# A change to a kernel

A Trainium2 kernel in raw Bass. Each change is traced through the code before it is run; then its result is given, and at the end why.

## The inputs

The reference program's inputs, by name, type and shape:

~~~text
L0_attn_x: float32 [4, 1024, 128]
L0_attn_c_attn_w: float32 [384, 128]
L0_attn_c_attn_b: float32 [384]
L0_attn_q2l_w: float32 [32, 8]
L0_attn_q2l_b: float32 [32]
L0_attn_kv2l_w: float32 [32, 8]
L0_attn_kv2l_b: float32 [32]
L0_attn_l2o_w: float32 [8, 32]
L0_attn_l2o_b: float32 [8]
L0_attn_wqk_w: float32 [32, 32]
L0_attn_wqk_b: float32 [32]
L0_attn_cproj_w: float32 [128, 128]
L0_attn_cproj_b: float32 [128]
L0_ffn_router_w: float32 [8, 128]
L0_ffn_w1: float32 [8, 128, 256]
L0_ffn_w2: float32 [8, 256, 128]
L0_c: float32 [4, 128]
L0_wmod: float32 [128, 768]
L1_attn_norm_w: float32 [128]
L1_attn_W1: float32 [128, 128]
L1_attn_W2: float32 [128, 128]
L1_attn_Wlast: float32 [128, 128]
L1_attn_conv_w: float32 [128, 3]
L1_attn_conv_b: float32 [128]
L1_attn_A: float32 [64]
L1_attn_Bw: float32 [64, 128]
L1_attn_Bb: float32 [64]
L1_attn_Cw: float32 [128, 64]
L1_attn_Cb: float32 [128]
L1_attn_Dw: float32 [128, 128]
L1_attn_Db: float32 [128]
L1_attn_dw: float32 [64, 128]
L1_attn_db: float32 [64]
L1_ffn_gate_weight: float32 [8, 128]
L1_ffn_W1: float32 [8, 128, 512]
L1_ffn_b1: float32 [8, 512]
L1_ffn_W2: float32 [8, 512, 128]
L1_ffn_b2: float32 [8, 128]
L1_ffn_Ws1: float32 [128, 512]
L1_ffn_bs1: float32 [512]
L1_ffn_Ws2: float32 [512, 128]
L1_ffn_bs2: float32 [128]
L1_c: float32 [4, 128]
L1_wmod: float32 [128, 768]
L2_attn_W_qkv: float32 [128, 3072]
L2_attn_W_out: float32 [1024, 128]
L2_ffn_W_fc: float32 [512, 128]
L2_ffn_W_proj: float32 [128, 512]
L2_c: float32 [4, 128]
L2_wmod: float32 [128, 768]
L3_attn_Wq: float32 [1024, 128]
L3_attn_Wk: float32 [256, 128]
L3_attn_Wv: float32 [256, 128]
L3_attn_Wo: float32 [128, 1024]
L3_ffn_weight: float32 [128, 128]
L3_ffn_aux_weight1: float32 [128, 128]
L3_ffn_aux_weight2: float32 [128, 128]
L3_ffn_bias: float32 [128]
L3_c: float32 [4, 128]
L3_wmod: float32 [128, 768]
~~~

## The kernel

This version passes the check below. Parts that the changes do not touch are left out, as marked.

~~~python
from contextlib import ExitStack
import numpy as np
import concourse.bass as bass
from concourse import mybir
F32, BF16, I32, U32, F32R = (mybir.dt.float32, mybir.dt.bfloat16, mybir.dt.int32, mybir.dt.uint32,
                             mybir.dt.float32r)
ALU, ACT, AX = mybir.AluOpType, mybir.ActivationFunctionType, mybir.AxisListType.X
ds = bass.ds
P = 128
B, T, C = 4, 1024, 128
NT = T // P
NTILES = B * NT
CHUNK = 512
NCH = T // CHUNK
# ... lines 15 to 19 left out
EXPERTS = 8
# ... lines 21 to 42 left out
def wait_apart(eng, sem, value):
    eng.wait_ge(sem, value)
    eng.sem_inc(APART["sem"], 1)
LN_SEMS = "ln_stats ln_aggr ln_eps ln_rstd ln_xn ln_tr hT_ready"
def open_ln(nc, ctx, t, tag):
    open_sb(nc, ctx, t, **{
        "ln_st" + tag: ([P, NT, 6], F32), "ln_mv" + tag: ([P, NT, 2], F32), "ln_ve" + tag: ([P, NT], F32),
        "ln_rs" + tag: ([P, NT], F32), "xn" + tag: ([P, NT, C], F32)})
    for n in ("ln_st", "ln_mv", "ln_ve", "ln_rs", "xn"):
# ... lines 52 to 63 left out
def ln_vector_scale(nc, dve, t, b):
    dve.wait_ge(t.ln_rstd, b + 1)
    for j in range(NT):
        nc.vector.tensor_scalar(t.xn[:, j, :], t.x[:, ds(b * NT + j, 1), :], t.ln_mv[:, j, 0:1],
# ... lines 68 to 73 left out
def ln_tensor_transpose(nc, pe, t, b):
    for j in range(NT):
        if j % 4 == 0:
            pe.wait_ge(t.ln_xn, b * NT + (j + 4))
        mm = nc.tensor.transpose(t.ps_t[j // 4][:, (j % 4) * P:(j % 4 + 1) * P], t.xn[:, j, :], t.ident[:, :])
        if j % 4 == 3:
            mm.then_inc(t.ln_tr, 1)
def ln_vector_modulate(nc, dve, t, b, layer, scale, shift, hT):
    for c in range(NCH):
        dve.wait_ge(t.ln_tr, b * NCH + (c + 1))
        nc.vector.tensor_scalar(hT[c], t.ps_t[c][:, :], t.modT[:, ds(b + (layer * 6 + scale) * B, 1)],
                                t.modT[:, ds(b + (layer * 6 + shift) * B, 1)], ALU.mult, ALU.add)\
            .then_inc(t.hT_ready, 1)
def setup(nc, t, dram, weights):
    with ExitStack() as ctx:
# ... lines 89 to 93 left out
        with nc.Block() as block:
# ... lines 95 to 105 left out
            def _(pool):
                nc.gpsimd.memset(t.minus_half[:, :], -0.5).then_inc(t.id_zero, 1)
                nc.gpsimd.memset(t.ones[:, :], 1.0).then_inc(t.id_zero, 1)
                for m in (t.ident, t.tri):
                    nc.gpsimd.memset(m[:, :], 0.0).then_inc(t.id_zero, 1)
                pool.wait_ge(t.id_zero, 4)
                nc.gpsimd.affine_select(out=t.ident[:, :], in_=t.ident[:, :], compare_op=ALU.not_equal, fill=1.0, base=0,
# ... lines 113 to 120 left out
            def _(pe):
                pe.wait_ge(t.sil_done, 1)
                pe.wait_ge(t.wmod_loaded, 16)
                for l in range(LAYERS):
                    for j in range(6):
                        at = (l * 6 + j) * B
                        mm = nc.tensor.matmul(t.ps_o[0][:, at:at + B], t.wmod[:, l, j * C:(j + 1) * C],
# ... lines 128 to 130 left out
                for n in range(LAYERS * B):
# ... lines 132 to 134 left out
                    ps = t.ps_t[n % 2]
                    for i, j in enumerate((GA, GB) + ((SA, CA) if l == 1 else ())):
# ... lines 137 to 140 left out
            def _(dve):
# ... lines 142 to 146 left out
                for l in range(LAYERS):
                    for j in range(6):
                        at = (l * 6 + j) * B
                        nc.vector.tensor_scalar(t.modT[:, at:at + B], t.ps_o[0][:, at:at + B],
                                                1.0 if j in (CA, CB) else 0.0, None, ALU.add).then_inc(t.mod_done, 1)
                for n in range(LAYERS * B):
                    l, b = n // B, n % B
                    ps = t.ps_t[n % 2]
# ... lines 155 to 166 left out
                            .then_inc(t.mod_done, 1)
                    dve.wait_ge(t.abs_done, n + 1)
                    nc.vector.scalar_tensor_tensor(out=t.gate_rows[:, n, :], in0=t.g_abs[:, :], scalar=0.25,
                                                   in1=t.g_sign[:, :], op0=ALU.max, op1=ALU.mult)\
                        .then_inc(t.rows_done, 1)
# ... lines 172 to 183 stand in the diff
    chunks_of = [[c for c, (j, _, _) in enumerate(chunks) if j == i] for i in range(NT)]
    NQ = len(chunks)
    turns = [(i, k, min(2, i + 1 - k)) for i in range(NT) for k in range(0, i + 1, 2)]
    turns_of = [[c for c, (j, _, _) in enumerate(turns) if j == i] for i in range(NT)]
# ... lines 188 to 193 stand in the diff
            "hT" + tag: ([P, T], F32), "wbuf" + tag: ([P, 3 * C], F32),
            "qT" + tag: ([P, 2, T], F32), "kT" + tag: ([P, 2, T], F32), "vv" + tag: ([P, 2, NT, C], F32),
            "sc" + tag: ([P, SLOTS, H, T], F32), "pT" + tag: ([P, 2, NT * H, 2 * P], F32),
            "oT" + tag: ([P, groups * T], F32), "mask" + tag: ([P, CHUNK], F32),
            "low" + tag: ([P, SLOTS * H], F32), "low0" + tag: ([P, SLOTS * H], F32),
            "rsum" + tag: ([P, SLOTS * H], F32), "rinv" + tag: ([P, SLOTS * H], F32),
            "att_out" + tag: ([P, C], F32), "table_in" + tag: ([P, 1], F32)})
        for n in "hT wbuf qT kT vv sc pT oT mask low low0 rsum rinv att_out table_in".split():
            t[n] = t[n + tag]
        open_sems(nc, ctx, t, f"att{layer}_", LN_SEMS + " w_here unit_done kq_read v_read table_here mask_zero mask_here "
# ... lines 204 to 211 stand in the diff
            else:
                pe.wait_ge(t.kq_read, KQ_READ[u])
        def units_at(n, s):
            return [(n, kind, c) for kind, c in UNITS_OF[n] if UNIT_AT[kind, c] == s]
        def last_unit(n):
# ... lines 217 to 222 stand in the diff
            return slice(h * D, (h + 1) * D)
        def over_batches(start, group, finish, eng):
            start()
            for b in range(B):
                next_b = b + 1 if b + 1 < B else None
                for g in range(groups):
                    group(b * groups + g, g, g % 2, g == 0, g == groups - 1, next_b if g >= groups - 2 else None)
                finish(b, next_b)
        with nc.Block() as block:
            @block.sync
            def _(sp):
                sp.sem_inc(t.unit_done, 1)
                for n in range(B * groups):
                    sp.wait_ge(t.unit_done, (MADE[last_unit(n - 1)] if n else 0) + 1)
                    sp.dma_start(t.wbuf[:, :], w_dram[n % groups, :, :]).then_inc(t.w_here, 16)
# ... lines 238 to 247 left out
            def _(pe):
                def unit(u, ps):
                    n, kind, c = u
                    if kind == "v":
                        for j in range(4):
                            mm = nc.tensor.matmul(ps[:, j * C:(j + 1) * C], t.hT[:, c * CHUNK + j * P:c * CHUNK + (j + 1) * P],
                                                  t.wbuf[:, 2 * C:3 * C], start=True, stop=True)
                    else:
                        w = 0 if kind == "q" else C
                        mm = nc.tensor.matmul(ps, t.wbuf[:, w:w + C], t.hT[:, c * CHUNK:(c + 1) * CHUNK],
                                              start=True, stop=True)
                    mm.then_inc(t.unit_done, 1)
                def unit_ahead(u, next_b):
                    n, kind, c = u
                    if (kind, c) == UNITS_OF[n][0]:
# ... lines 263 to 270 stand in the diff
                        await_unit_read(pe, (n, "q", i // 4))
                    pe.wait_ge(t.ev_done, n * (2 * NQ) + (2 * c - 2 + EV0))
                    for h in range(H):
                        mm = nc.tensor.matmul(SCORES[c % 2][h][:, 0:k1 - k0], t.qT[half(h), side, i * P:(i + 1) * P],
                                              t.kT[half(h), kv_side(n), k0:k1], start=True, stop=True)
                    mm.then_inc(t.qk_done, 1)
                def turn(n, c):
# ... lines 278 to 292 stand in the diff
                    for k in range(K):
                        q0 = 0 if k < K - 1 else P
                        for h in range(H):
                            mm = nc.tensor.matmul(VALUES[half(h), q0:2 * P], t.vv[:, kv_side(n), k, half(h)],
# ... lines 297 to 309 stand in the diff
                    wait_apart(pe, t.hT_ready, NCH)
                    pe.wait_ge(t.w_here, 16)
                    for k, (u, ps) in enumerate(first_units()):
                        if k >= 4:
                            await_unit_read(pe, ORDER[k - 4])
                        unit(u, ps)
                    for kind in "qv":
                        await_unit_read(pe, (0, kind, 1))
                    for i in range(3):
                        scores(0, chunks_of[i][0], 0)
                def group(n, g, side, first, last, next_b):
                    more = not last or next_b is not None
                    for s in range(NT):
                        tr = turns_of[s]
                        m, i = at(n, s + 3)
                        qk = chunks_of[i] if s + 3 < NT or more else []
# ... lines 326 to 333 stand in the diff
                            unit_ahead(u, next_b if last else None)
                        for c in tr[2:4]:
                            turn(n, c)
                        for c in qk:
                            scores(m, c, qk_side)
                        if s % 2 and s >= 3:
                            values(n, (s - 3) // 2)
                        elif s == 1 and not first:
                            values(n - 1, PAIRS - 1)
                def finish(b, next_b):
                    n = b * groups + (groups - 1)
# ... lines 345 to 352 stand in the diff
                        for q in range(groups):
                            mm = nc.tensor.matmul(t.ps_o[i % 2][:, 0:C], t.oT[:, q * T + i * P:q * T + (i + 1) * P],
                                                  t.w_out[layer][:, q, :], start=(q == 0), stop=(q == groups - 1))
                        mm.then_inc(t.out_done, 1)
                over_batches(start, group, finish, pe)
            @block.vector
            def _(dve):
                def evacuate(n, c):
                    i, k0, k1 = chunks[c]
                    wait_apart(dve, t.qk_done, n * NQ + (c + 1))
                    if k0:
                        wait_apart(dve, t.ev_done, n * (2 * NQ) + (2 * c + EV0))
# ... lines 365 to 384 left out
                def take_output(n, g, j):
                    dve.wait_ge(t.pv_done, n * PAIRS + (j + 1 + PV0))
                    nc.vector.tensor_copy(t.oT[:, ds(g * T + j * 2 * P, 2 * P)], VALUES[:, 0:2 * P]).then_inc(t.o_done, 1)
                def unit(u, ps):
                    n, kind, c = u
                    if kind == "v":
                        dve.wait_ge(t.unit_done, MADE[u] + 1)
                        nc.vector.tensor_copy(t.vv[:, kv_side(n), 4 * c:4 * c + 4, :], ps.rearrange("p (j c) -> p j c", c=C))\
# ... lines 393 to 399 stand in the diff
                def residual(b, i):
                    dve.wait_ge(t.out_done, b * NT + (i + 1))
                    nc.vector.tensor_tensor(t.att_out[:, :], t.ps_o[i % 2][:, 0:C], t.gate_rows[:, ds(b + layer * B, 1), 0:C],
                                            ALU.mult).then_inc(t.scaled_done, 1)
                    dve.wait_ge(t.scaled_done, b * NT + (i + 1 + SC0))
# ... lines 405 to 407 left out
                def start():
                    dve.sem_inc(t.ev_done, EV0)
                    dve.sem_inc(t.o_done, O0)
                    dve.sem_inc(t.pv_done, PV0)
                    dve.sem_inc(t.scaled_done, SC0)
                    ln_vector_normalise(nc, dve, t, 0)
                    ln_vector_modulate(nc, dve, t, 0, layer, CA, SA,
                                       [t.hT[:, c * CHUNK:(c + 1) * CHUNK] for c in range(NCH)])
                    for u, ps in first_units():
                        unit(u, ps)
# ... lines 418 to 421 left out
                def group(n, g, side, first, last, next_b):
                    more = not last or next_b is not None
                    for s in range(NT):
# ... lines 425 to 427 left out
                            row_scale(*at(n, s + 1))
                        if s % 2 == 0 and (s >= 4 or not first):
                            take_output(*((n, g, (s - 4) // 2) if s >= 4 else (n - 1, g - 1, (s + 4) // 2)))
                        if last and next_b is not None and s < 2:
                            norm_ahead(next_b, s)
# ... lines 433 to 439 stand in the diff
                            if s == 1:
                                ln_vector_stats(nc, t, next_b)
                            elif s == 2:
                                ln_vector_aggregate(nc, dve, t, next_b)
                            elif s == 4:
                                ln_vector_scale(nc, dve, t, next_b)
                def finish(b, next_b):
                    n = b * groups + (groups - 1)
                    take_output(n, groups - 1, PAIRS - 2)
                    take_output(n, groups - 1, PAIRS - 1)
# ... lines 450 to 453 left out
            def _(act):
                def exponential(n, i, h):
                    r, w = (i % SLOTS) * H + h, (i + 1) * P
                    act.wait_ge(t.ev_done, n * (2 * NQ) + (2 * chunks_of[i][-1] + h + 1 + EV0))
                    nc.scalar.activation(t.sc[:, i % SLOTS, h, 0:w], t.sc[:, i % SLOTS, h, 0:w], ACT.Exp,
                                         bias=t.low[:, r:r + 1], scale=-1.0, accum_out=t.rsum[:, r:r + 1])\
                        .then_inc(t.exp_done, 1)
                def copy(n, c):
                    i, k, m = turns[c]
# ... lines 463 to 469 stand in the diff
                    cols = slice(c * CHUNK, (c + 1) * CHUNK)
                    if kind != "v":
                        act.wait_ge(t.unit_done, MADE[u] + 1)
                    if kind == "q":
                        nc.scalar.mul(t.qT[:, n % 2, cols], ps, -D ** -0.5).then_inc(t.kq_read, 1)
# ... lines 475 to 481 stand in the diff
                    for i in range(2):
                        for h in range(H):
                            exponential(0, i, h)
                def group(n, g, side, first, last, next_b):
                    more = not last or next_b is not None
                    for s in range(NT):
                        tr = turns_of[s]
                        m, i = at(n, s + 2)
                        exp = s + 2 < NT or more
                        for c in tr[0:2]:
                            copy(n, c)
                        if exp:
                            exponential(m, i, 0)
                        for c in tr[2:4]:
                            copy(n, c)
# ... lines 497 to 503 stand in the diff
COMPOSING = "ca_w ca_b bd_q bd_kv bd_o rot qlb kvlb_col l2ob cprojT cpb_rows"
LQ, LRQ, LK, LRK, LV = range(5)
def compose_latent(nc, t):
    H = 4
    with ExitStack() as ctx:
        open_sb(nc, ctx, t, rep=([P, H + 1, P], F32))
        open_sems(nc, ctx, t, "lat_", "products_done rep_done bias_done rot_done sums_done const_ready")
        with nc.Block() as block:
            @block.vector
            def _(dve):
# ... lines 514 to 518 left out
                nc.vector.tensor_scalar(t.lat_b[:, 0:4], t.ps_o[0][:, 0:4], t.qlb[:, 0:1], None, ALU.add)\
                    .then_inc(t.bias_done, 1)
                nc.vector.tensor_scalar(t.lat_b[:, 4:12], t.ps_o[0][:, 4:12], t.kvlb_col[:, 0:1], None, ALU.add)\
                    .then_inc(t.bias_done, 1)
                nc.vector.tensor_copy(t.w_out[0][:, :, :], t.ps_t[0][:, :].rearrange("p (g c) -> p g c", c=C))\
# ... lines 524 to 527 left out
                for part, plain, turned in ((0, LQ, LRQ), (1, LK, LRK), (2, LV, None)):
# ... lines 529 to 531 left out
                    if turned is not None:
# ... lines 533 to 537 left out
                nc.vector.tensor_copy(t.lat_b[:, 12:20], t.ps_o[1][:, 0:8]).then_inc(t.const_ready, 1)
                nc.vector.tensor_tensor(t.out_b_rows[:, :], t.ps_t[1][:, 0:C], t.cpb_rows[:, :], ALU.add)\
                    .then_inc(t.const_ready, 1)
            @block.tensor
            def _(pe):
# ... lines 543 to 546 left out
                for part, bd in ((0, t.bd_q), (1, t.bd_kv), (2, t.bd_kv)):
                    for g in range(H):
                        nc.tensor.matmul(t.ps_o[0][:, part * H + g:part * H + g + 1], bd[:, g * P:(g + 1) * P],
                                         t.ca_b[:, part:part + 1], start=True, stop=True)
                for g in range(H):
                    mm = nc.tensor.matmul(t.ps_t[0][:, g * C:(g + 1) * C], t.bd_o[:, g * P:(g + 1) * P], t.cprojT[:, :],
# ... lines 553 to 556 left out
                nc.tensor.matmul(t.ps_o[1][:, 0:8], t.rot[:, :], t.lat_b[:, 0:8], start=True, stop=True)
                nc.tensor.matmul(t.ps_t[1][:, 0:C], t.rep[:, H, :], t.cprojT[:, :], start=True, stop=False)
                for g in range(H):
                    mm = nc.tensor.matmul(t.ps_t[1][:, 0:C], t.rep[:, g, :], t.w_out[0][:, g, :], start=False, stop=(g == H - 1))
                mm.then_inc(t.sums_done, 1)
def latent_attention(nc, t):
    H, D, G = 4, LATENT_DIM, 4
    UNITS = [(kind, c) for c in range(NCH) for kind in ("q", "rq", "k", "rk", "w", "v")]
    NU = len(UNITS)
    UNITS_AT = {s: (2 * s - 4, 2 * s - 3) for s in range(2, NT)}
# ... lines 567 to 570 left out
    chunks_of = [[c for c, (j, _, _) in enumerate(chunks) if j == i] for i in range(NT)]
    NQ = len(chunks)
    turns = [(i, k) for i in range(NT) for k in range(i + 1)]
    turns_of = [[c for c, (j, _) in enumerate(turns) if j == i] for i in range(NT)]
    NTC = len(turns)
    def at(n, i):
        return (n, i) if i < NT else (n + 1, i - NT)
    def split(s):
        tr = turns_of[s]
        cut = (len(tr) + 1) // 2
        return tr[:cut], UNITS_AT.get(s, ())[0:1], tr[cut:], UNITS_AT.get(s, ())[1:2]
    ring = []
    for s in range(NT):
        early, u0, late, u1 = split(s)
        ring += [("turn", c) for c in early] + [("unit", u) for u in u0] + [("turn", c) for c in late] + [("unit", u) for u in u1]
    place = {entry: k for k, entry in enumerate(ring)}
    assert len(ring) % 3 == 0
    with ExitStack() as ctx:
        open_ln(nc, ctx, t, tag)
        open_sb(nc, ctx, t, **{
            "hT" + tag: ([P, T], F32), "qT" + tag: ([P, 2, T], F32), "kT" + tag: ([P, 2, T], F32),
# ... lines 592 to 596 left out
        for n in "hT qT kT vv sc pT oT mask rope low low0 rsum rinv oR table_in".split():
            t[n] = t[n + tag]
        open_sems(nc, ctx, t, "att0_", LN_SEMS + " unit_done rope_read side_read rope_q rope_k table_here mask_zero mask_here "
                  "qk_done ev_done exp_done tr_done copied pv_done rinv_done spread_done oR_done o_done "
                  "out_done biased_done scaled_done x_done")
        SCORES = [t.ps_s[h // 2][:, (h % 2) * CHUNK:(h % 2 + 1) * CHUNK] for h in range(H)]
        RING, VALUES = (t.ps_t[0], t.ps_t[1], t.ps_o[1]), t.ps_o[0]
        EV0, CP0, PV0, OR0, OT0, SC0 = 4, 2, 1, 1, 2, 1
# ... lines 605 to 610 left out
        def await_unit_read(pe, n, u):
            kinds = ["wv".find(kind) >= 0 for kind, _ in UNITS[:u + 1]]
            if kinds[u]:
                pe.wait_ge(t.side_read, n * SIDE_UNITS + kinds.count(True))
            else:
                pe.wait_ge(t.rope_read, n * ROPE_UNITS + kinds.count(False))
        def bank_of(kind, c):
            return RING[place[kind, c] % 3]
        def await_bank(pe, n, kind, c, units):
            k, m = place[kind, c] - 3, n
            while k >= 0 and ring[k][0] == "unit" and not units:
                k -= 3
            if k < 0:
                k, m = k % 3 + len(ring) - 3, n - 1
            what, c = ring[k]
            if what == "unit":
                await_unit_read(pe, m + 1, c)
            else:
                pe.wait_ge(t.copied, n * NTC + (c + 1 + CP0 - (0 if m is n else NTC)))
# ... lines 630 to 636 left out
        with nc.Block() as block:
            @block.tensor
            def _(pe):
                def unit(n, g, u, ps):
                    kind, c = UNITS[u]
                    cols = slice(c * CHUNK, (c + 1) * CHUNK)
                    if kind == "v":
                        for j in range(4):
                            mm = nc.tensor.matmul(ps[:, j * C:(j + 1) * C], t.hT[:, c * CHUNK + j * P:c * CHUNK + (j + 1) * P],
                                                  t.w_lat[:, g, LV, :], start=True, stop=True)
                    elif kind == "w":
                        pe.wait_ge(t.rope_q, n * NCH + (c + 1))
                        mm = nc.tensor.matmul(ps, t.wqk_bd[:, :], t.rope[:, 0, :], start=True, stop=True)
                    else:
                        part = {"q": LQ, "rq": LRQ, "k": LK, "rk": LRK}[kind]
                        mm = nc.tensor.matmul(ps, t.w_lat[:, g, part, :], t.hT[:, cols], start=True, stop=True)
                    mm.then_inc(t.unit_done, 1)
                def unit_ahead(n, g, u, next_b):
                    if u == 0 and next_b is not None:
                        pe.wait_ge(t.hT_ready, next_b * NCH + NCH)
                    await_bank(pe, n, "unit", u, True)
                    unit(n + 1, g, u, bank_of("unit", u))
                def scores(n, c, side):
                    i, k0, k1 = chunks[c]
                    if k0 == 0 and i in (0, 4):
                        await_unit_read(pe, n, UNITS.index(("w", i // 4)))
                        pe.wait_ge(t.rope_k, n * NCH + (i // 4 + 1))
                    pe.wait_ge(t.ev_done, n * (H * NQ) + (H * c + EV0))
# ... lines 665 to 668 left out
                def turn(n, c, units):
                    i, k = turns[c]
                    if k == 0:
                        pe.wait_ge(t.exp_done, n * (NT * H) + H * (i + 1))
                    await_bank(pe, n, "turn", c, units)
                    for h in range(H):
                        mm = nc.tensor.transpose(bank_of("turn", c)[:, h * P:(h + 1) * P], row(i, h, k * P, (k + 1) * P),
                                                 t.ident[:, :])
                    mm.then_inc(t.tr_done, 1)
                def values(n, i, side, ahead=None):
                    pe.wait_ge(t.copied, n * NTC + (turns_of[i][-1] + 1 + CP0))
                    if i in (0, 4):
                        await_unit_read(pe, n, UNITS.index(("v", i // 4)))
                    pe.wait_ge(t.oR_done, n * NT + (i + OR0))
                    if ahead is not None:
                        pe.wait_ge(t.hT_ready, ahead)
                    for k in range(i + 1):
                        for h in range(H):
                            mm = nc.tensor.matmul(VALUES[quarter(h), 0:P], t.vv[:, side, k, quarter(h)],
# ... lines 688 to 690 left out
                    for h in range(H):
                        r = (i % 2) * H + h
                        mm = nc.tensor.matmul(VALUES[quarter(h), P:2 * P], t.rinv[:, r:r + 1].to_broadcast([P, D]),
                                              t.ident[:, :], start=True, stop=True)
                    mm.then_inc(t.spread_done, 1)
                def norm_ahead(n, b, c):
                    if c:
                        pe.wait_ge(t.hT_ready, b * NCH + c)
                    pe.wait_ge(t.oR_done, n * NT + (c + OR0))
                    pe.wait_ge(t.ln_xn, b * NT + 4 * (c + 1))
                    for j in range(4):
                        mm = nc.tensor.transpose(VALUES[:, j * P:(j + 1) * P], t.xn[:, 4 * c + j, :], t.ident[:, :])
                    mm.then_inc(t.ln_tr, 1)
                def start():
                    ln_tensor_transpose(nc, pe, t, 0)
                    wait_apart(pe, t.hT_ready, NCH)
                    for u in range(NU):
                        if u >= 4:
                            await_unit_read(pe, 0, u - 4)
                        unit(0, 0, u, SCORES[u % 4])
                    for u in range(NU - 4, NU):
                        await_unit_read(pe, 0, u)
                    scores(0, chunks_of[0][0], 0)
                    scores(0, chunks_of[1][0], 0)
                def group(n, g, side, first, last, next_b):
                    more = not last or next_b is not None
                    for s in range(NT):
# ... lines 718 to 725 left out
                        normed = last and next_b is not None
                        if s >= 1:
                            values(n, s - 1, side, next_b * NCH + s if normed and s < 3 else None)
                        elif not first:
                            values(n - 1, NT - 1, 1 - side)
                        if first and s == 0:
                            pe.wait_ge(t.scaled_done, n * 2 + SC0)
                        for c in early:
                            turn(n, c, more)
# ... lines 735 to 740 left out
                        for c in late:
                            turn(n, c, more)
                        for u in u1:
                            unit_ahead(n, (g + 1) % G, u, next_b if last else None)
                def finish(b, next_b):
# ... lines 746 to 750 left out
                    if next_b is not None:
                        await_unit_read(pe, n + 1, NU - 1)
                    else:
                        pe.wait_ge(t.copied, n * NTC + (NTC + CP0))
                    for i in range(NT):
                        if i >= 2:
                            pe.wait_ge(t.biased_done, b * NT + (i - 1))
                        for q in range(G):
                            mm = nc.tensor.matmul(t.ps_o[i % 2][:, 0:C], t.oT[:, q * T + i * P:q * T + (i + 1) * P],
# ... lines 760 to 763 left out
            def _(dve):
                def evacuate(n, c):
                    i, k0, k1 = chunks[c]
                    wait_apart(dve, t.qk_done, n * NQ + (c + 1))
                    if k0:
                        wait_apart(dve, t.ev_done, n * (H * NQ) + (H * c + EV0))
# ... lines 770 to 783 left out
                def take_output(n, i):
                    dve.wait_ge(t.spread_done, n * NT + (i + 1))
                    dve.wait_ge(t.o_done, n * NT + (i - 1 + OT0))
                    nc.vector.tensor_copy(t.oR[:, i % 2, :], VALUES[:, 0:2 * P]).then_inc(t.oR_done, 1)
                def unit(n, g, u, ps):
                    kind, c = UNITS[u]
                    if kind in "wv":
                        return
                    part = ("q", "rq", "k", "rk").index(kind)
                    b = (0, 12, 4, 16)[part] + g
                    table = (t.cos, t.sin)[part % 2]
                    dve.wait_ge(t.unit_done, n * NU + (u + 1))
                    if kind == "k":
                        dve.wait_ge(t.rope_k, n * NCH + c)
                    nc.vector.scalar_tensor_tensor(out=t.rope[:, part, :], in0=ps, scalar=t.lat_b[:, b:b + 1],
                                                   in1=table[:, c * CHUNK:(c + 1) * CHUNK], op0=ALU.add, op1=ALU.mult)\
                        .then_inc(t.rope_read, 1)
                def norm_ahead(b, c):
                    dve.wait_ge(t.ln_tr, b * NCH + (c + 1))
                    nc.vector.tensor_scalar(t.hT[:, c * CHUNK:(c + 1) * CHUNK], VALUES[:, :],
                                            t.modT[:, ds(b + CA * B, 1)], t.modT[:, ds(b + SA * B, 1)], ALU.mult, ALU.add)\
                        .then_inc(t.hT_ready, 1)
                def residual(b, i):
                    dve.wait_ge(t.out_done, b * NT + (i + 1))
                    nc.vector.tensor_tensor(t.xn[:, 0, :], t.ps_o[i % 2][:, 0:C], t.out_b_rows[:, :], ALU.add)\
                        .then_inc(t.biased_done, 1)
                    dve.wait_ge(t.biased_done, b * NT + (i + 1))
                    nc.vector.tensor_tensor(t.xn[:, 0, :], t.xn[:, 0, :], t.gate_rows[:, ds(b, 1), 0:C], ALU.mult)\
                        .then_inc(t.scaled_done, 1)
                    dve.wait_ge(t.scaled_done, b * NT + (i + 1 + SC0))
                    nc.vector.tensor_tensor(t.x[:, ds(b * NT + i, 1), :], t.x[:, ds(b * NT + i, 1), :],
                                            t.xn[:, 0, :].unsqueeze(1), ALU.add).then_inc(t.x_done, 1)
                    dve.wait_ge(t.x_done, b * NT + (i + 1))
                def start():
                    dve.wait_ge(t.x_loaded, 16)
                    dve.sem_inc(t.ev_done, EV0)
                    dve.sem_inc(t.pv_done, PV0)
                    dve.sem_inc(t.oR_done, OR0)
                    dve.sem_inc(t.o_done, OT0)
                    dve.sem_inc(t.scaled_done, SC0)
                    ln_vector_normalise(nc, dve, t, 0)
                    ln_vector_modulate(nc, dve, t, 0, 0, CA, SA, [t.hT[:, c * CHUNK:(c + 1) * CHUNK] for c in range(NCH)])
                    for u in range(NU):
                        unit(0, 0, u, SCORES[u % 4])
# ... lines 828 to 830 left out
                def group(n, g, side, first, last, next_b):
                    more = not last or next_b is not None
                    for s in range(NT):
                        m, i = at(n, s + 2)
                        qk = chunks_of[i] if s + 2 < NT or more else []
                        units = UNITS_AT.get(s, ()) if more else ()
                        done = (n, s - 1) if s >= 1 else (n - 1, NT - 1)
                        if s >= 1 or not first:
# ... lines 839 to 841 left out
                        if s >= 1 or not first:
                            take_output(*done)
                        if last and next_b is not None and s < 2:
                            norm_ahead(next_b, s)
                        for u in units[0:1]:
                            unit(n + 1, (g + 1) % G, u, bank_of("unit", u))
                        for c in qk[1:2]:
                            evacuate(m, c)
                        for u in units[1:2]:
                            unit(n + 1, (g + 1) % G, u, bank_of("unit", u))
                        if next_b is not None and not last:
                            if s == 1:
                                ln_vector_stats(nc, t, next_b)
                            elif s == 2:
                                ln_vector_aggregate(nc, dve, t, next_b)
                            elif s == 4:
# ... lines 858 to 866 left out
            def _(act):
                def exponential(n, i, h):
                    r, w = (i % 4) * H + h, (i + 1) * P
                    act.wait_ge(t.ev_done, n * (H * NQ) + (H * chunks_of[i][-1] + h + 1 + EV0))
# ... lines 871 to 873 left out
                def copy(n, c):
                    i, k = turns[c]
                    act.wait_ge(t.tr_done, n * NTC + (c + 1))
                    act.wait_ge(t.pv_done, n * NT + (i - 1 + PV0 + 0))
                    nc.scalar.copy(t.pT[:, k * H:(k + 1) * H, :],
                                   bank_of("turn", c).rearrange("p (j c) -> p j c", c=P)).then_inc(t.copied, 1)
                def unit(n, u, side, ps):
                    kind, c = UNITS[u]
                    if kind not in "wv":
                        return
                    act.wait_ge(t.unit_done, n * NU + (u + 1))
                    if kind == "w":
                        nc.scalar.activation(t.qT[:, side, c * CHUNK:(c + 1) * CHUNK], ps, ACT.Identity,
                                             bias=t.wqk_b[:, 0:1]).then_inc(t.side_read, 1)
                    else:
                        nc.scalar.copy(t.vv[:, side, 4 * c:4 * c + 4, :], ps.rearrange("p (j c) -> p j c", c=C))\
                            .then_inc(t.side_read, 1)
                def start():
                    act.sem_inc(t.copied, CP0)
                    nc.scalar.activation(t.table_in[:, :], t.minus_half[:, 0:1], ACT.Exp).then_inc(t.table_here, 1)
                    for u in range(NU):
                        unit(0, u, 0, SCORES[u % 4])
                    for h in range(H):
                        exponential(0, 0, h)
                def group(n, g, side, first, last, next_b):
                    more = not last or next_b is not None
                    for s in range(NT):
                        tr = turns_of[s]
                        cut = (len(tr) + 1) // 2
                        m, i = at(n, s + 1)
                        heads = range(H) if s + 1 < NT or more else ()
                        units = UNITS_AT.get(s, ()) if more else ()
                        for h in heads[0:1]:
                            exponential(m, i, h)
                        for c in tr[:cut]:
# ... lines 909 to 911 left out
                        for u in units[0:1]:
                            unit(n + 1, u, 1 - side, bank_of("unit", u))
                        for c in tr[cut:]:
# ... lines 915 to 917 left out
                        for u in units[1:2]:
                            unit(n + 1, u, 1 - side, bank_of("unit", u))
# ... lines 920 to 923 left out
            def _(pool):
                def unit(n, u, side):
                    kind, c = UNITS[u]
                    if kind == "rq":
                        pool.wait_ge(t.rope_read, n * ROPE_UNITS + (c * 4 + 2))
                        nc.gpsimd.tensor_tensor(t.rope[:, 0, :], t.rope[:, 0, :], t.rope[:, 1, :], ALU.add).then_inc(t.rope_q, 1)
                    elif kind == "rk":
                        pool.wait_ge(t.rope_read, n * ROPE_UNITS + (c * 4 + 4))
                        nc.gpsimd.tensor_tensor(t.kT[:, side, c * CHUNK:(c + 1) * CHUNK], t.rope[:, 2, :], t.rope[:, 3, :],
                                                ALU.add).then_inc(t.rope_k, 1)
# ... lines 934 to 938 left out
                def start():
# ... lines 940 to 945 left out
                    for u in range(NU):
                        unit(0, u, 0)
                def group(n, g, side, first, last, next_b):
                    more = not last or next_b is not None
                    for s in range(NT):
                        if s >= 1:
                            normalise(n, g, s - 1)
                        elif not first:
                            normalise(n - 1, g - 1, NT - 1)
                        for u in UNITS_AT.get(s, ()) if more else ():
                            unit(n + 1, u, 1 - side)
                        if next_b is not None and not last and s == 2:
# ... lines 958 to 961 left out
def experts_tensor(nc, pe, t, b, w1, w2, hT, nf, units, extra=None, between=None, follows=False):
    per_b = len(units)
    def hidden(u):
        c, e = units[u]
        for f in range(nf):
# ... lines 967 to 969 left out
            nc.tensor.matmul(t.ps_h[i % 4], w1(e, f), hT(c), start=True, stop=True).then_inc(t.h_done, 1)
    def product(u):
        c, e = units[u]
# ... lines 973 to 975 left out
        for j in range(4):
            more = extra is not None and e == 0
# ... lines 978 to 990 left out
def experts_scalar(nc, act, t, b, nf, units, func, bias, between=None, follows=False):
    per_b = len(units)
    for u, (c, e) in enumerate(units):
# ... lines 994 to 1001 left out
def experts_vector(nc, dve, t, b, units, weight, layer, ne, between=None):
    per_b = len(units)
    for u, (c, e) in enumerate(units):
        first, last = e == units[0][1], (u + 1 == per_b or units[u + 1][0] != c)
        dve.wait_ge(t.y_done, b * per_b + (u + 1))
        for j in range(4):
            src = t.ps_y[u % 2][:, j * C:(j + 1) * C]
            w = weight(b, c, j, e)
            if first:
                if w is None:
# ... lines 1012 to 1034 left out
def open_ffn(nc, ctx, t, layer, nf):
# ... lines 1036 to 1040 left out
    t["ps_y"] = t.ps_o
def moe_top2(nc, t):
    F, NF = 256, 2
    units = [(c, e) for c in range(NCH) for e in range(EXPERTS)]
    E8 = EXPERTS
    STEP = 8
    with ExitStack() as ctx:
# ... lines 1048 to 1052 left out
        with nc.Block() as block:
            @block.tensor
            def _(pe):
                def route(b):
                    pe.wait_ge(t.hT_ready, b * NCH + NCH)
                    for j in range(NT):
                        mm = nc.tensor.matmul(t.ps_t[0][:, j * E8:(j + 1) * E8], t.f0_hT[:, b % 2, j * P:(j + 1) * P],
# ... lines 1060 to 1150 left out
def gated_scan(nc, t):
    H, PAIRS = 64, B // 2
    with ExitStack() as ctx:
# ... lines 1154 to 1167 left out
        with nc.Block() as block:
            @block.scalar
            def _(act):
# ... lines 1171 to 1192 left out
                def take_turned(b):
                    for c in range(NCH):
# ... lines 1195 to 1198 left out
                        nc.scalar.copy(t.s_xnT[:, b % 2, 2 + c * CHUNK:2 + (c + 1) * CHUNK], t.ps_t[c]).then_inc(t.tev_done, 1)
# ... lines 1200 to 1298 left out
            def _(pe):
# ... lines 1300 to 1302 left out
                def turn(b):
# ... lines 1304 to 1490 left out
def moe_global(nc, t):
    F, NF = 512, 4
    NE = EXPERTS + 1
    units = [(c, e) for c in range(NCH) for e in range(NE)]
    E8 = EXPERTS
    BITS = 30
    with ExitStack() as ctx:
# ... lines 1498 to 1504 left out
        with nc.Block("gates") as block:
            @block.tensor
            def _(pe):
                await_loads(pe, t, "gwT")
                with pe.Fori(0, B) as b:
                    ln_tensor_transpose(nc, pe, t, b)
                    pe.wait_ge(t.hT_ready, b * NCH + NCH)
# ... lines 1512 to 1517 left out
                for i in range(BITS):
                    pe.wait_ge(t.v, 7 + 3 * i)
                    nc.tensor.matmul(t.ps_o[1][:, 0:2], t.ones[:, :], t.cnt[:, :], start=True, stop=True).then_inc(t.mm, 1)
# ... lines 1521 to 1535 left out
            def _(dve):
# ... lines 1537 to 1541 left out
                with dve.Fori(0, B) as b:
                    ln_vector_normalise(nc, dve, t, b)
                    ln_vector_modulate(nc, dve, t, b, 1, CB, SB, [t.hid[:, 0, c, :] for c in range(NCH)])
                    for c in range(NCH):
                        dve.wait_ge(t.hT_ready, b * NCH + (c + 1))
                        nc.vector.tensor_copy(t.g_hT[:, ds(b * T + c * CHUNK, CHUNK)], t.hid[:, 0, c, :]).then_inc(t.h_done, 1)
                    dve.wait_ge(t.lg_ps, b + 1)
                    nc.vector.tensor_copy(t.sc[:, ds(b * NT, NT), :],
                                          t.ps_o[0][:, 0:NT * E8].rearrange("p (j e) -> p j e", e=E8)).then_inc(t.lg_done, 1)
# ... lines 1551 to 1593 left out
                for k in range(NTILES // 4):
                    dve.wait_ge(t.gate_tr, k + 1)
                    nc.vector.tensor_copy(t.gateT[:, k * CHUNK:(k + 1) * CHUNK], t.ps_t[k % 2][0:NE, :]).then_inc(t.m1, 1)
# ... lines 1597 to 1630 left out
def ln_scalar_modulate(nc, act, t, b, layer, scale, shift, hT):
    for c in range(NCH):
        act.wait_ge(t.ln_tr, b * NCH + (c + 1))
        nc.scalar.activation(hT[c], t.ps_t[c][:, :], ACT.Identity, bias=t.modT[:, b + (layer * 6 + shift) * B:b + (layer * 6 + shift) * B + 1],
                             scale=t.modT[:, b + (layer * 6 + scale) * B:b + (layer * 6 + scale) * B + 1]).then_inc(t.hT_ready, 1)
def spiking_mlp(nc, t):
    NF = 4
    U = NCH * NF
    with ExitStack() as ctx:
# ... lines 1640 to 1643 left out
        with nc.Block() as block:
            @block.tensor
            def _(pe):
                def hidden(b, i):
                    c, f = i // NF, i % NF
                    if f == 0:
                        pe.wait_ge(t.hT_ready, b * NCH + (c + 1))
# ... lines 1651 to 1664 left out
                for b in range(B):
                    if b:
                        pe.wait_ge(t.hT_ready, b * NCH)
# ... lines 1668 to 1691 left out
            def _(dve):
                FIRES = SEQ_STEPS
                def first(b, c):
# ... lines 1695 to 1753 left out
def linear_chain(nc, t, out):
    with ExitStack() as ctx:
# ... lines 1756 to 1759 left out
        with nc.Block() as block:
# ... lines 1761 to 1768 left out
            def _(pe):
                await_loads(pe, t, "f3_w f3_a1 f3_a2 f3_bias")
                ps = t.ps_s[0]
                nc.tensor.transpose(ps[:, 0:C], t.f3_w[:, :], t.ident[:, :]).then_inc(t.weight_ps, 1)
# ... lines 1773 to 1775 left out
                nc.tensor.transpose(ps[:, 0:C], t.f3_m[:, 1, :], t.ident[:, :]).then_inc(t.weight_ps, 1)
# ... lines 1777 to 1779 left out
                for b in range(B):
                    if b:
                        pe.wait_ge(t.hT_ready, b * NCH)
                    ln_tensor_transpose(nc, pe, t, b)
                    for c in range(NCH):
                        pe.wait_ge(t.hT_ready, b * NCH + (c + 1))
# ... lines 1786 to 2023 left out
~~~

## The check

Each version is built for the chip and then run in the instruction-level simulator with its race detector on. The run must end, and the outputs must be finite and agree with the reference within bounds. A version can fail by a data race, a semaphore race, a deadlock, NaN or inf, wrong values, a read of memory that it has not written, or a refusal by the build. The simulator fills memory that was never written with NaN and refuses most reads of bytes that still belong to an earlier tile. The race detector takes semaphore waits and drains, with what follows from them, as order. Queue order serves between TensorE's matmuls and transposes, except in the row-tile case below; on another engine it does not order a compute instruction's write after an earlier compute instruction's read, whatever the distance. It also counts as data races, when nothing orders them, two engines on one PSUM bank and 32-partition quadrant, reads included; two matmuls from different row tiles of one tiling mode into one bank and quadrant; and two Pool instructions in which different Q7 cores both read or both write the same 16 partitions, the cores being counted from each operand's start partition. A wait on an engine's compute instruction covers its earlier compute instructions. Most reads of SBUF or PSUM bytes last written under another tensor's name are refused, padding included.

## Change 1, to the kernel above

~~~diff
--- before.py
+++ after.py
@@ -172,12 +172,6 @@
 def paired_attention(nc, t, layer, groups, w_dram, shared):
     H, D = 2, 64
     PAIRS = NT // 2
-    UNIT_AT = {("k", 0): 2, ("q", 0): 3, ("v", 0): 4, ("k", 1): 5, ("q", 1): 6, ("v", 1): 7}
-    UNITS_OF = [[unit for unit in UNIT_AT if n % shared == 0 or unit[0] == "q"] for n in range(B * groups)]
-    ORDER = [(n, kind, c) for n in range(B * groups) for kind, c in UNITS_OF[n]]
-    MADE = {u: k + 1 for k, u in enumerate(ORDER)}
-    KQ_READ = {u: k + 1 for k, u in enumerate([u for u in ORDER if u[1] != "v"])}
-    V_READ = {u: k + 1 for k, u in enumerate([u for u in ORDER if u[1] == "v"])}
     SLOTS = 4
     tag = f"_L{layer}"
     chunks = [(i, k, min((i + 1) * P, k + CHUNK)) for i in range(NT) for k in range(0, (i + 1) * P, CHUNK)]
@@ -188,6 +182,23 @@
     NTC = len(turns)
     def at(n, i):
         return (n, i) if i < NT else (n + 1, i - NT)
+    UNIT_AT = {("k", 0): 2, ("q", 0): 3, ("v", 0): 4, ("k", 1): 5, ("q", 1): 6, ("v", 1): 7}
+    UNITS_OF = [[unit for unit in UNIT_AT if n % shared == 0 or unit[0] == "q"] for n in range(B * groups)]
+    ORDER = [(n, kind, c) for n in range(B * groups) for kind, c in UNITS_OF[n]]
+    MADE = {u: k + 1 for k, u in enumerate(ORDER)}
+    KQ_READ = {u: k + 1 for k, u in enumerate([u for u in ORDER if u[1] != "v"])}
+    RING = []
+    for n in range(B * groups):
+        for s in range(NT):
+            tr = [(n, "turn", c) for c in range(len(turns)) if turns[c][0] == s]
+            if n % groups == groups - 1 and s < NCH and n + 1 < B * groups:
+                norm = [(n, "norm", s)]
+            else:
+                norm = []
+            units = [u for u in ORDER if u[0] == n + 1 and UNIT_AT[u[1:]] == s]
+            RING += tr[0:2] + norm + units + tr[2:4]
+    PLACE = {entry: k for k, entry in enumerate(RING)}
+    V_READ = {u: k + 1 for k, u in enumerate([u for u in ORDER if u[1] == "v"])}
     with ExitStack() as ctx:
         open_ln(nc, ctx, t, tag)
         open_sb(nc, ctx, t, **{
@@ -204,8 +215,8 @@
                   "qk_done ev_done exp_done tr_done copied pv_done rinv_done norm_done o_done "
                   "out_done scaled_done x_done")
         SCORES = [[t.ps_s[slot][:, h * CHUNK:(h + 1) * CHUNK] for h in range(H)] for slot in range(2)]
-        TURNED, VALUES, MISC = t.ps_t, t.ps_o[0], t.ps_o[1]
-        EV0, O0, CP0, PV0, SC0 = 4, 1, 2, 2, 1
+        BANKS, VALUES = (t.ps_t[0], t.ps_t[1], t.ps_o[1]), t.ps_o[0]
+        EV0, O0, PV0, SC0 = 4, 1, 2, 1
         def await_unit_read(pe, u):
             if u[1] == "v":
                 pe.wait_ge(t.v_read, V_READ[u])
@@ -217,6 +228,21 @@
             return (n,) + UNITS_OF[n][-1]
         def first_units():
             return [((0,) + u, SCORES[k // 2 % 2][k % 2]) for k, u in enumerate(UNITS_OF[0])]
+        def bank_of(entry):
+            return BANKS[PLACE[entry] % 3]
+        def await_bank(pe, entry):
+            k = PLACE[entry]
+            now = entry[0] - (0 if entry[1] in ("turn", "norm") else 1)
+            if PLACE[entry] % 3 == 2 and now % groups == 0 and now:
+                pe.wait_ge(t.scaled_done, now // groups * NT + SC0)
+            if k >= 3:
+                n, kind, c = RING[k - 3]
+                if kind == "turn":
+                    pe.wait_ge(t.copied, n * NTC + c + 1)
+                elif kind == "norm":
+                    pe.wait_ge(t.hT_ready, (n // groups + 1) * NCH + c + 1)
+                else:
+                    await_unit_read(pe, (n, kind, c))
         def kv_side(n):
             return n // shared % 2
         def half(h):
@@ -263,8 +289,8 @@
                         pe.wait_ge(t.w_here, n * 16 + 16)
                         if next_b is not None:
                             pe.wait_ge(t.hT_ready, next_b * NCH + NCH)
-                    await_unit_read(pe, ORDER[MADE[u] - 2])
-                    unit(u, MISC)
+                    await_bank(pe, u)
+                    unit(u, bank_of(u))
                 def scores(n, c, side):
                     i, k0, k1 = chunks[c]
                     if i in (0, 4) and k0 == 0:
@@ -278,15 +304,15 @@
                     i, k, m = turns[c]
                     if c == turns_of[i][0]:
                         pe.wait_ge(t.norm_done, n * (NT * H) + H * (i + 1))
-                    pe.wait_ge(t.copied, n * NTC + (c - 1 + CP0))
+                    await_bank(pe, (n, "turn", c))
                     for q in range(m):
                         for h in range(H):
-                            mm = nc.tensor.transpose(TURNED[c % 2][:, (q * H + h) * P:(q * H + h + 1) * P],
+                            mm = nc.tensor.transpose(bank_of((n, "turn", c))[:, (q * H + h) * P:(q * H + h + 1) * P],
                                                      t.sc[:, i % SLOTS, h, (k + q) * P:(k + q + 1) * P], t.ident[:, :])
                     mm.then_inc(t.tr_done, 1)
                 def values(n, j):
                     K = 2 * j + 2
-                    pe.wait_ge(t.copied, n * NTC + (turns_of[2 * j + 1][-1] + 1 + CP0))
+                    pe.wait_ge(t.copied, n * NTC + turns_of[2 * j + 1][-1] + 1)
                     if j in (0, 2):
                         await_unit_read(pe, (n - n % shared, "v", j // 2))
                     pe.wait_ge(t.o_done, n * PAIRS + (j + O0))
@@ -297,13 +323,10 @@
                                                   t.pT[:, j % 2, k * H + h, q0:2 * P], start=(k == 0), stop=(k == K - 1))
                     mm.then_inc(t.pv_done, 1)
                 def norm_ahead(n, b, c):
-                    if c:
-                        pe.wait_ge(t.hT_ready, b * NCH + c)
-                    else:
-                        await_unit_read(pe, last_unit(n))
+                    await_bank(pe, (n, "norm", c))
                     pe.wait_ge(t.ln_xn, b * NT + 4 * (c + 1))
                     for j in range(4):
-                        mm = nc.tensor.transpose(MISC[:, j * P:(j + 1) * P], t.xn[:, 4 * c + j, :], t.ident[:, :])
+                        mm = nc.tensor.transpose(bank_of((n, "norm", c))[:, j * P:(j + 1) * P], t.xn[:, 4 * c + j, :], t.ident[:, :])
                     mm.then_inc(t.ln_tr, 1)
                 def start():
                     ln_tensor_transpose(nc, pe, t, 0)
@@ -326,8 +349,6 @@
                         qk_side = side if s + 3 < NT else 1 - side
                         for c in tr[0:2]:
                             turn(n, c)
-                        if first and s == 2:
-                            pe.wait_ge(t.scaled_done, n + SC0)
                         if last and next_b is not None and s < 2:
                             norm_ahead(n, next_b, s)
                         for u in units_at(n + 1, s) if more else ():
@@ -345,8 +366,9 @@
                     values(n, PAIRS - 1)
                     await_loads(pe, t, f"w_out{layer}")
                     pe.wait_ge(t.o_done, n * PAIRS + (PAIRS + O0))
-                    if next_b is not None:
-                        await_unit_read(pe, last_unit(n + 1))
+                    for u in (last_unit(n + 1),) if next_b is not None else ():
+                        await_unit_read(pe, u)
+                    pe.wait_ge(t.copied, n * NTC + NTC)
                     for i in range(NT):
                         if i >= 2:
                             pe.wait_ge(t.scaled_done, b * NT + (i - 1 + SC0))
@@ -393,7 +415,7 @@
                             .then_inc(t.v_read, 1)
                 def norm_ahead(b, c):
                     dve.wait_ge(t.ln_tr, b * NCH + (c + 1))
-                    nc.vector.tensor_scalar(t.hT[:, c * CHUNK:(c + 1) * CHUNK], MISC[:, :],
+                    nc.vector.tensor_scalar(t.hT[:, c * CHUNK:(c + 1) * CHUNK], bank_of((b * groups - 1, "norm", c))[:, :],
                                             t.modT[:, ds(b + (layer * 6 + CA) * B, 1)],
                                             t.modT[:, ds(b + (layer * 6 + SA) * B, 1)], ALU.mult, ALU.add)\
                         .then_inc(t.hT_ready, 1)
@@ -433,7 +455,7 @@
                         for c in qk[0:1]:
                             evacuate(m, c)
                         for u in units_at(n + 1, s) if more else ():
-                            unit(u, MISC)
+                            unit(u, bank_of(u))
                         for c in qk[1:2]:
                             evacuate(m, c)
                         if next_b is not None and not last:
@@ -463,7 +485,7 @@
                     act.wait_ge(t.tr_done, n * NTC + (c + 1))
                     act.wait_ge(t.pv_done, n * PAIRS + (i // 2 - 1 + PV0))
                     nc.scalar.copy(t.pT[:, i // 2 % 2, k * H:(k + m) * H, (i % 2) * P:(i % 2 + 1) * P],
-                                   TURNED[c % 2][:, 0:m * H * P].rearrange("p (j c) -> p j c", c=P))\
+                                   bank_of((n, "turn", c))[:, 0:m * H * P].rearrange("p (j c) -> p j c", c=P))\
                         .then_inc(t.copied, 1)
                 def unit(u, ps):
                     n, kind, c = u
@@ -475,7 +497,6 @@
                     elif kind == "k":
                         nc.scalar.copy(t.kT[:, kv_side(n), cols], ps).then_inc(t.kq_read, 1)
                 def start():
-                    act.sem_inc(t.copied, CP0)
                     nc.scalar.activation(t.table_in[:, :], t.minus_half[:, 0:1], ACT.Exp).then_inc(t.table_here, 1)
                     for u, ps in first_units():
                         unit(u, ps)
@@ -497,7 +518,7 @@
                         if exp:
                             exponential(m, i, 1)
                         for u in units_at(n + 1, s) if more else ():
-                            unit(u, MISC)
+                            unit(u, bank_of(u))
                 def finish(b, next_b):
                     pass
                 over_batches(start, group, finish, act)
~~~

### Trace

1. The hunks in diff order.
- Unit tables move below `at`. A list `RING` and its index `PLACE` are added.
- `BANKS` = `t.ps_t[0]`, `t.ps_t[1]`, `t.ps_o[1]` replaces `TURNED` and `MISC`. `CP0` goes.
- `bank_of` and `await_bank` are new. They use `copied`, `hT_ready`, `kq_read`, `v_read` and `scaled_done`.
- PE `unit_ahead`, `turn` and `norm_ahead` take bank and wait from the ring. `values` loses `CP0`.
- PE `group` loses the `scaled_done` wait at `s == 2`.
- PE `finish` adds a wait on `copied`.
- The DVE and ACT readers take `bank_of(...)`. ACT `start` loses `act.sem_inc(t.copied, CP0)`.

2. Does the ring order equal PE issue order? `turns` has 1,1,2,2,3,3,4,4 entries for s = 0..7, so NTC is 20. PE `group` issues `tr[0:2]`, then `norm_ahead`, then the units of n+1, then `tr[2:4]`. The ring builds `tr[0:2] + norm + units + tr[2:4]`. The norm condition `n % groups == groups - 1 and s < NCH and n + 1 < B * groups` is `last and next_b is not None and s < 2`. For the last n, `ORDER` holds no unit of n+1, as `more` is false there. The orders agree, and units of n = 0 are never looked up, since `first_units` uses `SCORES`.

3. The names. `(n, "turn", c)`, `(n, "norm", s)` and `(n, "k", 0)` are distinct keys. `UNIT_AT[u[1:]]` gets `(kind, c)`. DVE `norm_ahead(b, c)` with b = next_b asks for `(b * groups - 1, "norm", c)`, which is the PE's n. All three engines compute the same bank. A printed line between the old and new place of the tables does not need them. `t.ps_t[0]` is passed whole as `ps`, with `rearrange`, just as `RING` in `latent_attention` does. A turn fills at most 2·2·128 = 512 fp32 columns, one 2 KiB bank, the Trainium skill's limit for PSUM.

4. The counts. Old turn wait: `n*NTC + (c - 1 + 2)` with a seed of 2, hence c-1 real copies in group n, i.e. turn c-2 read. New: `n * NTC + c + 1` for the entry's own c, without a seed, hence turn c itself read. `values` for j = 0: last turn of i = 1 is c = 1, and the wait is n·20+2, two real copies. Both agree. For the norm at n = groups-1, c = 0: (0+1)·2+0+1 = 3; `start` made 2 and the ahead c = 0 makes the third. Unit entries go to `await_unit_read`, with the tables unchanged. Unprinted DVE lines might name `copied`, which cannot be checked; the printed uses are all converted.

5. Does each bank's next write follow its last read? Entry k uses bank k%3 and waits for the reader of k-3, the previous user of that bank. Turn is read by ACT, norm by DVE, q and k by ACT, v by DVE, and each wait names the semaphore that this reader increments. For k < 3: `ps_t` was read by `ln_vector_modulate`, and `wait_apart(pe, t.hT_ready, NCH)` in `start` precedes. `ps_o[1]` has no earlier use in this block. Closed by the k-3 wait, PSUM bank rule included.

6. `ps_o[1]` against the output projection. `finish` writes `t.ps_o[i % 2]`, which now includes a ring bank. Pending readers could be ACT copies, ACT unit reads, DVE v reads and norm. `pe.wait_ge(t.copied, n * NTC + NTC)` covers turn 19 and all earlier ACT instructions. ACT reads q1 at the end of step 6, before step 7's copies, so that is covered too. v1 is waited for by `last_unit(n + 1)`. The norm reads were awaited by `hT_ready` in `unit_ahead` at the first unit. Nothing is left open, also for the last batch, where only `copied` is needed.

7. The other direction: does the next batch overwrite `ps_o` before `residual` read it? The first op of `residual` reads `t.ps_o[i % 2]` and increments `scaled_done`; after batch b-1 the value is b·8+1. `await_bank` waits `now // groups * NT + SC0` for bank 2 where `now % groups == 0 and now`; for b = 1 that is 9, all eight reads. For a unit, `now` is entry[0]-1, the group in which it is issued. So the first bank-2 entry of the batch waits. `ps_o[0]` as `VALUES`: the first write is `values(n, 0)` at s = 3, as `s == 1 and not first` is false. Steps 0 to 2 hold at least 1+1+2 = 4 consecutive ring entries, so one is bank 2, and the wait precedes it. The removed line is replaced.

8. The removed waits in `norm_ahead`. Old c = 0 waited for `last_unit(n)` to be read. Does `hT` lose protection? DVE overwrites `hT` after `ln_tr`, incremented by a transpose issued after all unit matmuls of group n. The Trainium skill states that matmuls complete in program order, so `ln_tr` covers them. The removed c = 1 wait only guarded `MISC`; its bank now has its own k-3 wait. The wait on the previous unit guarded `MISC` too; `qT`, `kT` and `vv` writes still follow `unit_done`, after the older `scores` and `values` on PE.

9. Can the shared ring deadlock? A full group: s=2 t0 t1 k0; s=3 t0 t1 q0; s=4 t0 t1 v0 t2; s=5 t0 t1 k1 t2; s=6 t0 t1 q1 t2 t3; s=7 t0 t1 v1 t2 t3.
- Within a step: t2 at s=4 waits t0 of s=4; t3 at s=6 waits t1. ACT copies these before `exponential(m, i, 0)`, so no later work is needed.
- t1 at s=5 waits v0, which DVE reads in step 4 after `evacuate(m, c)` for `qk[0:1]`. That needs the step-4 scores, which PE issues after t2 of step 4, before step 5.
- t0 at s=7 waits q1, read by ACT at the end of step 6 after `exponential` of (n+1, 0). Its scores were issued at PE step 5.
- The next group's t0 waits v1 of step 7, after step 7's scores.

10. Other ring shapes. q only: s=3 t0 t1 q0, s=4 t0 t1 t2, so t2 waits q0, read by ACT at the end of step 3. s=6 t0 t1 q1 t2 t3, s=7 t0..t3: t0 waits q1 and t3 waits t0 of the same step, copied before the exponentials. Last group: s=0 t0 norm, s=1 t0 norm, s=2 t0 t1 k0: t0 at s=2 waits norm 0, k0 waits norm 1. DVE reads these before the evacuations of steps 0 and 1, after `take_output(n - 1, 2)` whose `values` stands in PE step 7 of n-1. Norm 1 waits t0 of step 0. No cycle.

11. Could the earlier `scaled_done` wait hang? A bank-2 entry may now wait at s = 0. DVE `finish` needs only `out_done` from PE `finish`, and PE there waits for `scaled_done` i-1, already given by DVE in order. The new `copied` wait needs no PE work that is issued later. Closed by the issue order.

12. Semaphores. `copied` now has one incrementing engine and no seed; `scaled_done` and `hT_ready` keep their sources. Repeated waits by PE on a reached value are harmless.

13. Weighing. No fault was found. The riskiest access is the ring's use of `t.ps_o[1]` around `finish`. It is closed by `pe.wait_ge(t.copied, n * NTC + NTC)` and the wait on `last_unit(n + 1)` before and `pe.wait_ge(t.scaled_done, now // groups * NT + SC0)` after. What remains is the unprinted DVE lines. The forecast is that the version passes.

Verdict before the run: it passes the check (chance of passing: 88 in 100).

### Result

The version passed the check. It also gave the right result on a Trainium2 chip.

## Why change 1 passed

A near version deadlocked:

~~~text
DeadlockException: Deadlock detected!
simulate(): machine quiescent with 6 timeline(s) still parked — deadlock:
  Core 0: PE waits for DVE, DVE waits for PE.
  The program has branches, so an instruction said to be still to come may never run.
  Core 0: PE is stuck at I-21535 (EventSemaphore, just before kernel.py:282): att2_scaled_done (Sem153) is 1 and must be >= 9. DVE I-27953 (TensorTensor, kernel.py:423) would add 1, but comes 63 instructions after I-27874, where DVE is stuck; 31 more instructions would add to it.
[cut]
~~~

From that version to this one:

~~~diff
--- before.py
+++ after.py
@@ -233,6 +233,7 @@
         def await_bank(pe, entry):
             k = PLACE[entry]
-            if bank_of(entry) is BANKS[2] and entry[0] % groups == 0 and entry[0]:
-                pe.wait_ge(t.scaled_done, entry[0] // groups * NT + SC0)
+            now = entry[0] - (0 if entry[1] in ("turn", "norm") else 1)
+            if PLACE[entry] % 3 == 2 and now % groups == 0 and now:
+                pe.wait_ge(t.scaled_done, now // groups * NT + SC0)
             if k >= 3:
                 n, kind, c = RING[k - 3]
~~~

The easiest place to break is the wait that keeps a batch's first use of `t.ps_o[1]` behind the previous batch's `residual` reads. A unit entry carries group n+1, but `unit_ahead` issues it in group n. The line `now = entry[0] - (0 if entry[1] in ("turn", "norm") else 1)` turns the label back into the issuing group. `now % groups == 0 and now` then holds only once PE is inside a new batch, after its `finish`.

The near version tested `entry[0] % groups == 0`. Bank-2 units of group `groups`, issued in the last group of batch 0, therefore asked for 1·8+1 = 9. Those counts come from `residual`, which waits for `out_done` from the PE `finish` that still lies ahead. The message fits: `att2_scaled_done` is 1, the `SC0` seed, and must be >= 9. One add plus 31 more, 4·8 = 32, are still to come, and PE and DVE wait for each other. The two tests differ only for unit entries, and by the diffs' line numbers kernel.py:282 is the q or k matmul in `unit`, so the entry at which PE is stuck is a bank-2 unit.

Elsewhere the k-3 reader wait protects each bank, and `pe.wait_ge(t.copied, n * NTC + NTC)`, together with the wait on `last_unit(n + 1)`, protects `finish`. The deciding rule comes from the code: a wait must not need increments that follow the waiting engine's own later work.

The trace in hindsight. The forecast was right. Step 7 decided it: it read `now` as the issuing group and recounted 9 for b = 1; step 11 closed the hang by issue order. Step 11 is false in "DVE `finish` needs only `out_done` from PE `finish`": `take_output` there also waits on `pv_done`, and its last count comes from `values(n, PAIRS - 1)` at the head of PE `finish`. That stands before the output matmuls, so no cycle follows. Step 4 left unprinted DVE lines that might name `copied` as a doubt; the pass and the chip run show no fault from them in this version.

To carry over. When a wait's condition moves from a fixed place in the loop to a ring entry's label, check for each kind of entry which group issues it, and that the awaited increments do not depend on that engine's later work.
